# Expert phase: turning the gathered token rows with DMA transposes on the sync queue instead of TensorE transposes and VectorE copies

A Trainium2 kernel in raw Bass, reviewed for correctness before it was run.

## The reference

~~~python
import numpy as np
import jax
import jax.numpy as jnp
def _softmax(x, axis=-1):
    return jax.nn.softmax(x, axis=axis)
def _gelu(x):
    return jax.nn.gelu(x, approximate=True)
def _silu(x):
    return jax.nn.silu(x)
def _sigmoid(x):
    return jax.nn.sigmoid(x)
def _layernorm(x, axis=-1, eps=1e-05):
    m = jnp.mean(x, axis=axis, keepdims=True)
    v = jnp.var(x, axis=axis, keepdims=True)
    return (x - m) / jnp.sqrt(v + eps)
def _scatter_add(tgt, idx, src, axis=0):
    return tgt.at[idx].add(src)
def _segment_sum(src, seg, n):
    return jax.ops.segment_sum(src, seg, n)
kernel_name = 'mk_prb_d1_jaxref_r4_6372e9'
def setup_inputs(seed: int=0):
    np.random.seed(seed)
    _w = jnp.asarray
    def _L0_attn_setup():
        import jax, jax.numpy as jnp
        import numpy as np
        EMBED_DIM = 256
        NUM_HEADS = 16
        HEAD_DIM = EMBED_DIM // NUM_HEADS
        NUM_FEATS = 64
        YAT_EPS = 0.1
        BATCH = 4
        SEQ = 1024
        def _spherical_features(x, projection):
            x_norm = x / (jnp.linalg.norm(x, axis=-1, keepdims=True) + 1e-08)
            proj = jnp.einsum('bhsd,hfd->bhsf', x_norm, projection)
            return jax.nn.relu(proj) + YAT_EPS
        key = jax.random.key(seed)
        ks = jax.random.split(key, 6)
        s = 1.0 / np.sqrt(EMBED_DIM)
        return {'x': jax.random.normal(ks[0], (BATCH, SEQ, EMBED_DIM), jnp.float32), 'Wq': jax.random.normal(ks[1], (EMBED_DIM, EMBED_DIM), jnp.float32) * s, 'bq': jnp.zeros((EMBED_DIM,), jnp.float32), 'Wk': jax.random.normal(ks[2], (EMBED_DIM, EMBED_DIM), jnp.float32) * s, 'bk': jnp.zeros((EMBED_DIM,), jnp.float32), 'Wv': jax.random.normal(ks[3], (EMBED_DIM, EMBED_DIM), jnp.float32) * s, 'bv': jnp.zeros((EMBED_DIM,), jnp.float32), 'Wo': jax.random.normal(ks[4], (EMBED_DIM, EMBED_DIM), jnp.float32) * s, 'bo': jnp.zeros((EMBED_DIM,), jnp.float32), 'projection': jax.random.normal(ks[5], (NUM_HEADS, NUM_FEATS, HEAD_DIM), jnp.float32)}
    _L0_attn_in = _L0_attn_setup()
    def _L0_ffn_setup():
        import jax, jax.numpy as jnp
        import numpy as np
        NUM_EXPERTS = 8
        TOP_K = 2
        CAP_RATIO = 1.25
        INIT_STD = 0.02
        key = jax.random.key(seed)
        k1, k2, k3, k4 = jax.random.split(key, 4)
        B, T, H, F = (4, 512, 256, 1024)
        x = jax.random.normal(k1, (B, T, H), jnp.float32)
        router_w = jax.random.normal(k2, (NUM_EXPERTS, H), jnp.float32) * INIT_STD
        w1 = jax.random.normal(k3, (NUM_EXPERTS, H, F), jnp.float32) * INIT_STD
        w2 = jax.random.normal(k4, (NUM_EXPERTS, F, H), jnp.float32) * INIT_STD
        return {'x': x, 'router_w': router_w, 'w1': w1, 'w2': w2}
    _L0_ffn_in = _L0_ffn_setup()
    _d = {'L0_attn_x': _L0_attn_in['x'], 'L0_attn_Wq': _L0_attn_in['Wq'], 'L0_attn_bq': _L0_attn_in['bq'], 'L0_attn_Wk': _L0_attn_in['Wk'], 'L0_attn_bk': _L0_attn_in['bk'], 'L0_attn_Wv': _L0_attn_in['Wv'], 'L0_attn_bv': _L0_attn_in['bv'], 'L0_attn_Wo': _L0_attn_in['Wo'], 'L0_attn_bo': _L0_attn_in['bo'], 'L0_attn_projection': _L0_attn_in['projection'], 'L0_ffn_router_w': _L0_ffn_in['router_w'], 'L0_ffn_w1': _L0_ffn_in['w1'], 'L0_ffn_w2': _L0_ffn_in['w2']}
    _x0 = _d['L0_attn_x']
    _d['L0_attn_x'] = jax.random.normal(jax.random.fold_in(jax.random.key(seed), 1), (8, 1024, 256), dtype=_x0.dtype)
    del _x0
    return _d
def reference(L0_attn_x, L0_attn_Wq, L0_attn_bq, L0_attn_Wk, L0_attn_bk, L0_attn_Wv, L0_attn_bv, L0_attn_Wo, L0_attn_bo, L0_attn_projection, L0_ffn_router_w, L0_ffn_w1, L0_ffn_w2):
    def _L0_attn_ref(x, Wq, bq, Wk, bk, Wv, bv, Wo, bo, projection):
        import jax, jax.numpy as jnp
        import numpy as np
        EMBED_DIM = 256
        NUM_HEADS = 16
        HEAD_DIM = EMBED_DIM // NUM_HEADS
        NUM_FEATS = 64
        YAT_EPS = 0.1
        BATCH = 4
        SEQ = 1024
        def _spherical_features(x, projection):
            x_norm = x / (jnp.linalg.norm(x, axis=-1, keepdims=True) + 1e-08)
            proj = jnp.einsum('bhsd,hfd->bhsf', x_norm, projection)
            return jax.nn.relu(proj) + YAT_EPS
        b, s, _ = x.shape
        def heads(t):
            return jnp.transpose(t.reshape(b, s, NUM_HEADS, HEAD_DIM), (0, 2, 1, 3))
        Q = heads(x @ Wq + bq)
        K = heads(x @ Wk + bk)
        V = heads(x @ Wv + bv)
        Qp = _spherical_features(Q, projection)
        Kp = _spherical_features(K, projection)
        KV = jnp.einsum('bhsf,bhsd->bhfd', Kp, V)
        QKV = jnp.einsum('bhsf,bhfd->bhsd', Qp, KV)
        K_sum = jnp.sum(Kp, axis=2)
        normalizer = jnp.einsum('bhsf,bhf->bhs', Qp, K_sum)[..., None]
        normalizer = jnp.maximum(normalizer, 1e-06)
        out = QKV / normalizer
        out = jnp.transpose(out, (0, 2, 1, 3)).reshape(b, s, EMBED_DIM)
        return out @ Wo + bo
    def _L0_ffn_ref(x, router_w, w1, w2):
        import jax, jax.numpy as jnp
        import numpy as np
        NUM_EXPERTS = 8
        TOP_K = 2
        CAP_RATIO = 1.25
        INIT_STD = 0.02
        B, T, H = x.shape
        E, K = (NUM_EXPERTS, TOP_K)
        xf = x.reshape(-1, H)
        N = xf.shape[0]
        P = N * K
        capacity = int(CAP_RATio * N * K / E) + 1 if False else int(CAP_RATIO * N * K / E) + 1
        logits = xf @ router_w.T
        probs = jax.nn.softmax(logits, axis=-1)
        k_probs, k_idx = jax.lax.top_k(probs, K)
        k_probs = k_probs / jnp.sum(k_probs, axis=-1, keepdims=True)
        flat_e = k_idx.reshape(-1)
        onehot = jax.nn.one_hot(flat_e, E, dtype=jnp.int32)
        rank = jnp.take_along_axis(jnp.cumsum(onehot, axis=0) - 1, flat_e[:, None], axis=1)[:, 0]
        keep = rank < capacity
        slot = jnp.minimum(rank, capacity - 1)
        token_id = jnp.arange(P) // K
        dispatched = jnp.where(keep[:, None], xf[token_id], 0.0)
        buf = jnp.zeros((E, capacity, H), x.dtype).at[flat_e, slot].add(dispatched)
        h = jax.nn.silu(jnp.einsum('ech,ehf->ecf', buf, w1))
        out_buf = jnp.einsum('ecf,efh->ech', h, w2)
        pair_out = out_buf[flat_e, slot] * keep[:, None].astype(x.dtype)
        combined = jnp.sum(pair_out.reshape(N, K, H) * k_probs[..., None], axis=1)
        return combined.reshape(B, T, H) + x
    x = L0_attn_x
    xn = _layernorm(x, axis=-1)
    x = x + _L0_attn_ref(xn, L0_attn_Wq, L0_attn_bq, L0_attn_Wk, L0_attn_bk, L0_attn_Wv, L0_attn_bv, L0_attn_Wo, L0_attn_bo, L0_attn_projection) + _L0_ffn_ref(xn, L0_ffn_router_w, L0_ffn_w1, L0_ffn_w2)
    return x
_drawn_inputs = setup_inputs
def setup_inputs(seed=0):
    import zlib
    import numpy as np
    out = dict(_drawn_inputs(seed))
    spreads = {'L0_attn_bq': (0.0, 0.8),
     'L0_attn_bk': (0.0, 0.8),
     'L0_attn_bv': (0.0, 0.1),
     'L0_attn_bo': (0.0, 0.1)}
    factors = {'L0_attn_Wq': 5.889, 'L0_attn_Wk': 5.289, 'L0_attn_Wv': 2.89, 'L0_attn_projection': 8.0}
    for name, (base, spread) in spreads.items():
        noise = np.random.default_rng([zlib.crc32(name.encode()), seed]).standard_normal(out[name].shape)
        drawn = base * np.exp(spread * noise) if base else spread * noise
        out[name] = jnp.asarray(drawn.astype(out[name].dtype))
    for name, factor in factors.items():
        out[name] = (out[name] * factor).astype(out[name].dtype)
    return out
~~~

## The kernel before

This version passed the check below.

Parts that the change does not touch are left out, as marked.

~~~python
from contextlib import ExitStack
import concourse.bass as bass
from concourse import mybir
P = 128
B, S, D = 8, 1024, 256
H, HD, F = 16, 16, 64
E, TOPK, FF = 8, 2, 1024
N = B * S
CAP = int(1.25 * N * TOPK / E) + 1
NT = S // P
HT = NT // 2
HS = HT * P
KC = D // P
PAIRS = H // 2
KVW = 2 * (HD + 1)
WCOLS = 3 * D + E
TS = 256
MT = (N * TOPK + E * (TS - 1)) // TS
RROWS = -(-CAP // TS) * TS
TRASH = E * RROWS
DUMP = TRASH + TS
META_ROWS = DUMP + N * TOPK
GRP = 8
XR = 4
NG = -(-MT // GRP)
LASTG = MT - (NG - 1) * GRP
assert LASTG >= 5 and NG > 2
W_SCALE = 16.0
R_SCALE = 256.0
H_SCALE = 64.0
P_SCALE = 1.0 / 16.0
EPSF = 0.1 * P_SCALE
MAGIC = 1597463007.0
F32, F16, I32, U32 = mybir.dt.float32, mybir.dt.float16, mybir.dt.int32, mybir.dt.uint32
ALU = mybir.AluOpType
ACT = mybir.ActivationFunctionType
AX = mybir.AxisListType
PASSES = ((0, 0), (0, 1), (1, 0))
# ... lines 39 to 42 left out
BODY = (attn("rank", "vsum", "kvT") + prep("xT0", "xT1") + attn("cn", "ab0", "ab1", "ab2", "ab3") + prep("xT2", "xT3")
        + attn("oT0", "oT1", "ab4", "ab5", "ab6", "ab7") + prep("v0", "v1", "nrm0", "v2", "nrmT0", "v3")
        + attn("out0", "out1", "oT2", "oT3") + prep("v4", "v5") + attn("out2", "out3") + prep("v6", "nrm1", "v7", "nrmT1"))
PREP = [u for u in BODY if u[0] == "prep"]
TAIL = [u for u in BODY if u[0] == "attn"]
PLAN = {"first": PREP, "body": BODY, "tail": TAIL}
PER = {"prep": len(PREP), "attn": len(TAIL)}
NTH = {use: n + 1 for part in (PREP, TAIL) for n, use in enumerate(part)}
RANK_AT = {"body": 5, "tail": 2}
SMALL_BANKS = 3
BIG_BANKS = 4
assert len(BODY) % SMALL_BANKS == 0
ACT_READS = {"xT0", "xT1", "xT2", "xT3", "oT0", "oT1", "oT2", "oT3", "nrm0", "nrm1", "vsum", "cn"} | {f"v{t}" for t in range(NT)}
QK_USES, FEAT_USES, QF_USES = 2 * 4, 2 * NT + 2 * PAIRS, 2 * PAIRS
# ... lines 57 to 61 left out
def small_use(phase, use, b):
# ... lines 63 to 69 left out
    if phase == "first":
        return nth % SMALL_BANKS, None, None
    before = (PREP if isinstance(b, int) and b == 0 else BODY)[n - SMALL_BANKS]
    return nth % SMALL_BANKS, before, b if before[0] == "prep" else b - 1
class Chain:
# ... lines 75 to 88 left out
def moe_attention(nc, x, Wq, bq, Wk, bk, Wv, bv, Wo, bo, proj_t, router_t, w1, w2, out):
    xrows = x.rearrange("b s d -> (b s) d")
    orows = out.rearrange("b s d -> (b s) d")
    xs = nc.dram_tensor("xn_split", [N + P, 2 * D], F16, kind="Internal").ap()
    meta = nc.dram_tensor("slot_table", [META_ROWS, 2], I32, kind="Internal").ap()
    wsplit = nc.dram_tensor("experts_split", [E, P, 4, 2, 1024], F16, kind="Internal").ap()
    with ExitStack() as ctx:
        def sb(name, shape, dt):
            return ctx.enter_context(nc.sbuf_tensor(name, shape, dt))
        def sem(name):
            return ctx.enter_context(nc.semaphore(name))
        bank = [ctx.enter_context(nc.psum_tensor(f"bank{i}", [P, 512], F32)) for i in range(8)]
# ... lines 101 to 124 left out
        AREA = 16384 + 166528 + 2048
        EXPERT = 4 * 2 * 1024
# ... lines 127 to 143 left out
        xn = view([HT, D], F32)
        xhl = [view([HT, 2, D], F16) for _ in range(2)]
        xT = [view([2 * KC, HS], F16) for _ in range(2)]
        q32 = [view([HS], F32) for _ in range(3)]
        q_hl = [view([KC, 2, HS], F16) for _ in range(2)]
        k_hl = [view([KC, 2, HS], F16) for _ in range(2)]
        sq = view([2, KC, HS], F32)
        v32 = view([NT, D + E], F32)
# ... lines 152 to 154 left out
        rk = [view([KC, 512], F32) for _ in range(2)]
        rq = view([PAIRS, 2, HS], F16)
        kvt = view([256], F32)
        cs_b = view([H, HD + 1], F32)
        kvf = view([PAIRS, KVW], F32)
        kv_hl = view([2, PAIRS, KVW], F16)
        cn_b = view([H, HD + 1], F32)
        nT = view([HS], F32)
# ... lines 163 to 168 left out
        dn = view([HT, H], F32)
        o_hl = view([HT, 2, D], F16)
        oT = view([HT, 2 * KC, P], F16)
        osb = [view([2, D], F32) for _ in range(2)]
        w_raw = [view([1024], F32) for _ in range(2)]
        w_st = [view([2, 1024], F16) for _ in range(2)]
        bn = view([NT, 6], F32)
        mv = view([NT, 2], F32)
# ... lines 177 to 182 left out
        oh = view([2, NT, E], F32)
        m16 = view([NT + 1, E], F16)
        rank = view([NT, E], F32)
        rsel = view([2, NT, E], F32)
# ... lines 187 to 195 left out
        vtmp = view([4, D], F32)
        stage = rq.rearrange("p a b c -> p (a b c)").bitcast(F32)
        raw_w = stage[:, 0:KC * WCOLS].rearrange("p (k n) -> p k n", k=KC)
        raw_o = stage[:, KC * WCOLS:KC * (WCOLS + D)].rearrange("p (k n) -> p k n", k=KC)
        raw_p = stage[:, KC * (WCOLS + D):KC * (WCOLS + D + 512)].rearrange("p (m n) -> p m n", m=KC)
        bv_row = stage[0:1, KC * (WCOLS + D + 512):KC * (WCOLS + D + 512) + D]
        clear = rk[0].rearrange("p a b -> p (a b)").bitcast(I32)[:, 0:2 * DUMP // P]
        zero_rows = rk[1].rearrange("p a b -> p (a b)").bitcast(F16)[:, 0:2 * D]
        tok_i = v32.bitcast(I32)[:, 0, 0:NT]
        dump_i = oh.bitcast(I32)[:, :, 0, :]
        we = area[:, 0:E * EXPERT // 2].bitcast(F16)
        cursor[0] = E * EXPERT // 2
        moe_xT = [view([2 * KC, TS], F16) for _ in range(2)]
        h32 = [view([2, TS], F32) for _ in range(4)]
        hT = [view([FF // P, 2, TS], F16) for _ in range(2)]
        y_sb = [view([2, D], F32) for _ in range(2)]
        weights_loaded = sem("weights_loaded")
        bias_split, bias_placed = sem("bias_split"), sem("bias_placed")
        proj_zeroed = sem("proj_zeroed")
        proj_loaded = sem("proj_loaded")
        consts_ready = sem("consts_ready")
        w_ready = sem("w_ready")
        x_plus_xn = sem("x_plus_xn")
        zero_stored = sem("zero_stored")
        norm_guess = sem("norm_guess")
# ... lines 221 to 254 left out
        meta_stored = sem("meta_stored")
        o_ready, o_high = sem("o_ready"), sem("o_high")
        o_split = sem("o_split")
        out_stored = [sem(f"out_stored{i}") for i in range(2)]
        w_in = [sem(f"w_in{i}") for i in range(2)]
        w_scaled, w_hi, w_lo = sem("w_scaled"), sem("w_hi"), sem("w_lo")
        w_out = [sem(f"w_out{i}") for i in range(2)]
        dve_prep, dve_attn, dve_table = sem("dve_prep"), sem("dve_attn"), sem("dve_table")
        tab_ready = sem("tab_ready")
        experts_in = sem("experts_in")
        meta_in = sem("meta_in")
        rows_in = [sem(f"rows_in{i}") for i in range(2)]
        mx_filled, mx_read = sem("mx_filled"), sem("mx_read")
        mh_filled, mh_silu = sem("mh_filled"), sem("mh_silu")
        mh_split = sem("mh_split")
        mh_step = sem("mh_step")
        my_filled, my_read = sem("my_filled"), sem("my_read")
        added = sem("added")
        block = ctx.enter_context(nc.Block())
        def small_ap(phase, part, name, b, eng=None):
            i, before, bb = small_use(phase, (part, name), b)
            if eng is not None and before is not None:
                eng.wait_ge(read[before[0], reader(before[1])], reads(before, bb))
            return small[i]
        def nth(part, name, b):
            return b * PER[part] + NTH[(part, name)]
        def wait_read(eng, part, name, b, wait=None):
            (wait or (lambda e, s_, v_: e.wait_ge(s_, v_)))(eng, read[part, reader(name)], reads((part, name), b))
        def f16(a):
            return a[:, :].bitcast(F16)
        def rows(ap, first, count):
            return ap[bass.ds(first, count), :]
        def hold(eng, s, value):
            if isinstance(value, int):
                eng.wait_ge(s, value)
                return
# ... lines 291 to 296 left out
        def w_load(sp, e, c):
# ... lines 298 to 303 left out
            if c >= 2:
                hold(sp, w_lo, e * 4 + c - 1)
            sp.dma_start(dst, src).then_inc(w_in[c % 2], 16)
        def w_store(sp, e, c):
            dst = ws_rows[bass.ds(e * P, P), c, :]
            hold(sp, w_lo, e * 4 + c + 1)
            sp.dma_start(dst, w_st[c % 2].rearrange("p h n -> p (h n)")).then_inc(w_out[c % 2], 16)
        def x_load(sp, b, half):
            src = xrows[bass.ds(b * S + half * HS, HS), :].rearrange("(t p) d -> p t d", p=P)
            hold(sp, resid_ready, (b - 1) * 2 + half + 1)
            sp.dma_start(x_in[half], src).then_inc(x_loaded[half], 16)
        def xs_store(sp, b, half):
            dst = xs[bass.ds(b * S + half * HS, HS), :].rearrange("(t p) n -> p t n", p=P)
            hold(sp, xl_split, b * 2 + half + 1)
            sp.dma_start(dst, xhl[half].rearrange("p t h n -> p t (h n)")).then_inc(xs_stored[half], 16)
        def out_store(sp, b, k):
            dst = orows[bass.ds(b * S + k * 2 * P, 2 * P), :].rearrange("(t p) d -> p t d", p=P)
            wait_read(sp, "attn", f"out{k}", b, hold)
            sp.dma_start(dst, osb[k % 2]).then_inc(out_stored[k % 2], 16)
        def sp_turn(sp, b, phase, x_next=True):
# ... lines 324 to 334 left out
            w_store(sp, b, 2)
            if body:
                w_load(sp, b + 1, 0)
            if body and x_next:
                x_load(sp, b + 2, 0)
            out_store(sp, b, 2)
            out_store(sp, b, 3)
            if body and x_next:
                x_load(sp, b + 2, 1)
            w_store(sp, b, 3)
            if body:
                w_load(sp, b + 1, 1)
        @block.sync
        def _(sp):
            for half in range(2):
                sp.dma_start(x_in[half], xrows[half * HS:(half + 1) * HS, :].rearrange("(t p) d -> p t d", p=P)) \
                    .then_inc(x_loaded[half], 16)
            for n, w in enumerate((Wq, Wk, Wv)):
                sp.dma_start(raw_w[:, :, n * D:(n + 1) * D], w.rearrange("(k p) n -> p k n", p=P)).then_inc(weights_loaded, 16)
            sp.dma_start(raw_w[:, :, 3 * D:], router_t.rearrange("(k p) n -> p k n", p=P)).then_inc(weights_loaded, 16)
            sp.dma_start(raw_o, Wo.rearrange("(k p) n -> p k n", p=P)).then_inc(weights_loaded, 16)
            sp.dma_start(bv_row, bv.rearrange("(a n) -> a n", a=1)).then_inc(weights_loaded, 16)
            sp.dma_start(bo_b[:, :], bo.rearrange("(a n) -> a n", a=1).broadcast_to([P, D])).then_inc(weights_loaded, 16)
            for n, v_ in enumerate((bq, bk)):
                sp.dma_start(bqk[:, n, :], v_.rearrange("(k p) -> p k", p=P),
                             allow_slow_non_contiguous=True).then_inc(weights_loaded, 16)
            sp.wait_ge(proj_zeroed, 1)
# ... lines 362 to 375 left out
            sp_turn(sp, 0, "body")
            with sp.Fori(1, B - 2) as b:
                sp_turn(sp, b, "body")
            sp_turn(sp, B - 2, "body", x_next=False)
# ... lines 380 to 383 left out
                    sp_turn(sp, B - 1, "tail")
                    for n in range(2):
                        sp.wait_ge(w_out[n], 16 * 2 * E)
                    wait_read(sp, "attn", "out3", B - 1)
                    for n in range(2):
                        sp.wait_ge(out_stored[n], 16 * 2 * B)
                    sp.wait_ge(meta_stored, 16 * TOPK * NT * B)
                    sp.wait_ge(tab_ready, 1)
                if e > 0:
                    sp.wait_ge(experts_in, 16 * e)
                sp.dma_start(we[:, e * EXPERT:(e + 1) * EXPERT],
                             wsplit[e].rearrange("p c h n -> p (c h n)")).then_inc(experts_in, 16)
            sp.wait_ge(experts_in, 16 * E)
        def w_high(act, e, c, first=False):
            hold(act, w_in[c % 2], (e * 2 + c // 2 + 1) * 16)
            if not (first and c < 2):
                hold(act, w_out[c % 2], (e * 2 + c // 2) * 16)
            nc.scalar.activation(w_raw[c % 2], w_raw[c % 2], ACT.Copy, scale=R_SCALE).then_inc(w_scaled, 1)
            hold(act, w_scaled, e * 4 + c + 1)
            nc.scalar.activation(w_st[c % 2][:, 0, :], w_raw[c % 2], ACT.Copy).then_inc(w_hi, 1)
        def qk_read_half(act, b, half, n0=0, n1=4):
            for n in range(n0, n1):
                t = half * 4 + n
                side, m = n // 2, n % 2
                act.wait_ge(qk_filled, b * QK_USES + t + 1)
                held = half * 4 + (0, -2, -1, 1)[n]
                if held > 0:
                    act.wait_ge(qk_split, b * QK_USES + held)
                elif not isinstance(b, int) or b > 0:
                    act.wait_ge(qk_split, (b - 1) * QK_USES + QK_USES + held)
                nc.scalar.activation(q32[n % 3], big[n % BIG_BANKS][:, :], ACT.Identity, bias=bqk[:, side, m:m + 1],
# ... lines 415 to 417 left out
        def k_relu(act, b, t):
            for m in range(KC):
                n = t * KC + m
                act.wait_ge(feat_filled, b * FEAT_USES + n + 1)
                if m == 0 and t >= 2:
                    act.wait_ge(kv_tile_done, b * NT + t - 1)
                nc.scalar.activation(rk[t % 2][:, m, :], big[n % BIG_BANKS][:, :], ACT.Relu).then_inc(feat_relu, 1)
# ... lines 425 to 432 left out
        def xn_high(act, b, half, first=False):
            if not first:
                hold(act, xs_stored[half], b * 16)
            act.wait_ge(xn_ready, b * 2 + half + 1)
            nc.scalar.copy(xhl[half][:, :, 0, :], xn).then_inc(xn_split, 1)
        def xT_copy(act, phase, b, half):
            for j in range(2):
                src = f16(take(act, phase, "prep", f"xT{2 * half + j}", b)).rearrange("p (t c q) -> p c t q", t=2, c=4)
                dst = xT[half].rearrange("p c (t q) -> p c t q", q=P)[:, :, 2 * j:2 * j + 2, :]
                nc.scalar.copy(dst, src).then_inc(prep_taken, 1)
# ... lines 443 to 453 left out
        def oT_copy(act, phase, b, half):
            for j in range(2):
                src = f16(take(act, phase, "attn", f"oT{2 * half + j}", b)).rearrange("p (t c q) -> p t c q", t=2, c=4)
                nc.scalar.copy(oT[:, 2 * j:2 * j + 2], src).then_inc(attn_taken, 1)
        def act_turn(act, b, phase, first=False):
# ... lines 459 to 513 left out
        def silu(act, t, u, first):
            for j in range(4):
                act.wait_ge(mh_filled, t * 4 + j + 1)
                if not first:
                    act.wait_ge(mh_split, t * 4 + j - 3)
                nc.scalar.activation(h32[j].rearrange("p a b -> p (a b)"), big[j][:, :], ACT.Silu,
                                     scale=1.0 / R_SCALE).then_inc(mh_silu, 1)
        def y_scale(act, t, u, first):
# ... lines 522 to 525 left out
            for a in range(2):
                nc.scalar.activation(y_sb[u % 2][:, a, :], yb[:, a * D:(a + 1) * D], ACT.Copy,
                                     scale=mt[:, u % GRP, a, 1:2].bitcast(F32)).then_inc(my_read, 1)
        @block.scalar
        def _(act):
# ... lines 531 to 552 left out
            for n in range(2):
                act.wait_ge(out_stored[n], 16 * 2 * B)
                act.wait_ge(w_out[n], 16 * 2 * E)
            def group(g, first=False, last=False):
                for u in range(LASTG if last else GRP):
                    silu(act, g * GRP + u, u, first and u == 0)
# ... lines 559 to 676 left out
        def o_project(pe, phase, b, half):
            for j in range(2):
                dst = small_ap(phase, "attn", f"out{2 * half + j}", b, pe)
                wait_read(pe, "attn", f"oT{2 * half + j}", b)
                for tl in range(2):
                    for i, (ol, wl) in enumerate(PASSES):
                        for m in range(KC):
                            mm = nc.tensor.matmul(dst[:, tl * D:(tl + 1) * D], oT[:, 2 * j + tl, ol * KC + m, :],
                                                  wo_hl[:, wl, m, :], start=(i == 0 and m == 0), stop=(i == 2 and m == KC - 1))
                mm.then_inc(attn_filled, 1)
        def count_ranks(pe, phase, b):
            dst = small_ap(phase, "attn", "rank", b, pe)
            pe.wait_ge(masks_ready, b + 1)
            m16f = m16.rearrange("p t e -> p (t e)")
            nc.tensor.matmul(dst[:, 0:(NT + 1) * E], tri[:, :], m16f, start=True, stop=False, skip_group_check=True)
            for s in range(1, NT + 1):
                mm = nc.tensor.matmul(dst[:, s * E:(NT + 1) * E], ones16[:, :], m16f[:, 0:(NT + 1 - s) * E],
                                      start=False, stop=(s == NT), skip_group_check=True)
            mm.then_inc(attn_filled, 1)
        def pe_turn(pe, b, phase):
# ... lines 697 to 704 left out
            pe.wait_ge(vsum_ready, b + 1)
            nc.tensor.matmul(dst[:, 0:H * (HD + 1)], cfeat[:, :], vsum.rearrange("p h d -> p (h d)"),
                             start=True, stop=True).then_inc(attn_filled, 1)
            kv_sum(pe, b, NT - 1)
# ... lines 709 to 711 left out
            for m in range(KC):
                mm = nc.tensor.transpose(dst[:, m * P:(m + 1) * P], kvt[:, m * P:(m + 1) * P], ident32[:, :])
            mm.then_inc(attn_filled, 1)
            q_features(pe, b, 0, 2, PAIRS)
# ... lines 716 to 718 left out
            pe.wait_ge(kvf_ready, b + 1)
            nc.tensor.matmul(dst[:, 0:PAIRS * KVW], cfeat[:, :], kvf.rearrange("p a c -> p (a c)"),
                             start=True, stop=True).then_inc(attn_filled, 1)
            for t in range(HT - 1):
# ... lines 723 to 742 left out
        def v_and_squares(pe, phase, b, half, attended=None):
            v_project(pe, phase, b, half * HT)
            v_project(pe, phase, b, half * HT + 1)
            if attended is not None:
                o_project(pe, phase, attended, 1)
            if half == 0:
                square_sums(pe, phase, b, half)
                v_project(pe, phase, b, 2)
                square_turn(pe, phase, b, half)
                v_project(pe, phase, b, 3)
            else:
                v_project(pe, phase, b, HT + 2)
                square_sums(pe, phase, b, half)
                v_project(pe, phase, b, HT + 3)
                square_turn(pe, phase, b, half)
        def rows_transpose(pe, g, u):
            dst = f16(bank[u % 2]).rearrange("p (c q) -> p c q", c=2 * KC)
            pe.wait_ge(rows_in[u % 2], (g * (GRP // 2) + u // 2 + 1) * 32)
            for a in range(2):
                for c in range(2 * KC):
                    mm = nc.tensor.transpose(dst[:, c, a * P:(a + 1) * P], xg[:, u % XR, a, c * P:(c + 1) * P], ident16[:, :])
            mm.then_inc(mx_filled, 1)
        def hidden(pe, t, u, first):
            e = pe.value_load(tab[0:1, 0, bass.ds(t, 1)], min_val=0, max_val=E - 1)
            hold(pe, experts_in, e * 16 + 16)
            pe.wait_ge(mx_read, t + 1)
            for j in range(4):
                if not first:
                    pe.wait_ge(mh_silu, t * 4 + j - 3)
                for i2 in range(2):
                    c = 2 * j + i2
                    for i, (wl, xl) in enumerate(PASSES):
                        for k in range(KC):
                            mm = nc.tensor.matmul(
                                big[j][:, i2 * TS:(i2 + 1) * TS],
                                we[:, bass.ds(e * EXPERT + (k * 2048 + wl * 1024 + c * P), P)],
                                moe_xT[u % 2][:, xl * KC + k, :], start=(i == 0 and k == 0), stop=(i == 2 and k == KC - 1))
                mm.then_inc(mh_filled, 1)
        def expert_out(pe, t, u, first):
            e = pe.value_load(tab[0:1, 0, bass.ds(t, 1)], min_val=0, max_val=E - 1)
            pe.wait_ge(mh_split, t * 4 + 4)
            if not first:
                pe.wait_ge(my_read, t * 2 - 2)
            yb = bank[6 + u % 2]
            for a in range(2):
                for c in range(FF // P):
                    for i, (hl, wl) in enumerate(PASSES):
                        off = (2 + c // 4) * 2048 + wl * 1024 + (c % 4) * D
                        mm = nc.tensor.matmul(yb[:, a * D:(a + 1) * D], hT[u % 2][:, c, hl, a * P:(a + 1) * P],
                                              we[:, bass.ds(e * EXPERT + off, D)],
                                              start=(c == 0 and i == 0), stop=(c == FF // P - 1 and i == 2))
            mm.then_inc(my_filled, 1)
        @block.tensor
        def _(pe):
            pe.wait_ge(pool_first, 19)
# ... lines 798 to 803 left out
            qk_project(pe, 0, 1, True)
            v_and_squares(pe, "first", 0, 1)
            pe.wait_ge(consts_ready, 1)
            pe_turn(pe, 0, "body")
            with pe.Fori(1, B - 1) as b:
                pe_turn(pe, b, "body")
            pe_turn(pe, B - 1, "tail")
            wait_read(pe, "attn", "out3", B - 1)
            pe.wait_ge(tab_ready, 1)
            def group(g, first=False, last=False):
                for u in range(LASTG if last else GRP):
                    t = g * GRP + u
                    hidden(pe, t, u, first and u == 0)
                    if not (last and u == LASTG - 1):
                        rows_transpose(pe, g, u + 1)
                    if not (first and u == 0):
                        expert_out(pe, t - 1, u - 1 + GRP, first and u <= 2)
            rows_transpose(pe, 0, 0)
            group(0, first=True)
            with pe.Fori(1, NG - 1) as g:
                group(g)
            group(NG - 1, last=True)
            expert_out(pe, MT - 1, LASTG - 1, False)
        def w_low(pool, e, c):
            hold(pool, w_hi, e * 4 + c + 1)
            nc.gpsimd.tensor_tensor(w_st[c % 2][:, 1, :], w_raw[c % 2], w_st[c % 2][:, 0, :], ALU.subtract).then_inc(w_lo, 1)
        def x_low(pool, b, half):
            hold(pool, xn_split, b * 2 + half + 1)
            nc.gpsimd.tensor_tensor(xhl[half][:, :, 1, :], xn, xhl[half][:, :, 0, :], ALU.subtract).then_inc(xl_split, 1)
            nc.gpsimd.tensor_tensor(x_in[half], x_in[half], xn, ALU.add).then_inc(x_plus_xn, 1)
        def resid_sum(pool, b, half, first=False):
            if not first:
                wait_read(pool, "attn", f"out{2 * half + 1}", b - 1, hold)
            hold(pool, x_plus_xn, b * 2 + half + 1)
            nc.gpsimd.tensor_tensor(resid[:, half * HT:(half + 1) * HT, :], x_in[half],
                                    bo_b[:, :].rearrange("p (a d) -> p a d", a=1).broadcast_to([P, HT, D]),
                                    ALU.add).then_inc(resid_ready, 1)
        def v_total(pool, b):
            wait_read(pool, "prep", "v7", b, hold)
            nc.gpsimd.tensor_tensor(vtmp, v32[:, 0:4, 0:D], v32[:, 4:8, 0:D], ALU.add).then_inc(pool_prep, 1)
            hold(pool, pool_prep, b * 2 + 1)
            nc.gpsimd.tensor_tensor(vtmp[:, 0:2, :], vtmp[:, 0:2, :], vtmp[:, 2:4, :], ALU.add).then_inc(pool_prep, 1)
            hold(pool, pool_prep, b * 2 + 2)
            nc.gpsimd.tensor_tensor(vsum[:, :, 0:HD], vtmp[:, 0, :].rearrange("p (h d) -> p h d", h=H),
                                    vtmp[:, 1, :].rearrange("p (h d) -> p h d", h=H), ALU.add).then_inc(vsum_ready, 1)
        def norm_refine(pool, b, half):
            g = nc.gpsimd
            steps = [(b * 2 + half) * 13]
            def link(ins, apart=False):
                ins.then_inc(pool_norm, 1)
                steps[0] += 1
                if apart:
                    hold(pool, pool_norm, steps[0])
                else:
                    pool.wait_ge(pool_norm, steps[0])
            hold(pool, norm_guess, b * 2 + half + 1)
            for _ in range(3):
                link(g.tensor_tensor(nu, nsq, ny, ALU.mult))
# ... lines 862 to 866 left out
        def scatter(pool, b):
            hold(pool, slots_ready, b + 1)
            for k in range(TOPK):
                for t in range(NT):
# ... lines 871 to 893 left out
        def _(pool):
# ... lines 895 to 900 left out
            g.memset(clear.rearrange("p (a c) -> p a c", c=2)[:, :, 0:1], N).then_inc(slots_cleared, 1)
            ch.step(g.memset(ident16[:, :], 0.0))
            ch.step(g.memset(ident32[:, :], 0.0))
            ch.step(g.memset(tri[:, :], 1.0))
# ... lines 905 to 908 left out
            ch.wait()
            for m in (ident16, ident32):
                ch.step(g.affine_select(out=m[:, :], in_=m[:, :], compare_op=ALU.not_equal, fill=1.0, base=0,
                                        pattern=[[-1, P]], channel_multiplier=1))
# ... lines 913 to 933 left out
            pool_turn(pool, 0, "body")
            with pool.Fori(1, B - 1) as b:
                pool_turn(pool, b, "body")
            pool_turn(pool, B - 1, "tail")
            pool.wait_ge(tab_ready, 1)
            pool.wait_ge(meta_stored, 16 * TOPK * NT * B)
            pool.wait_ge(zero_stored, 16)
            for n in range(2):
                pool.wait_ge(xs_stored[n], 16 * B)
            last_row = pool.to_reg(N - 1)
            def meta_load(t, u):
                row = pool.value_load(tab[0:1, 1, bass.ds(t, 1)], min_val=0, max_val=TRASH)
                src = meta[bass.ds(row, TS), :].rearrange("(a p) c -> p a c", p=P)
                pool.dma_start(mt[:, u % GRP, :, :], src).then_inc(meta_in, 16)
            def gather(t, u):
                if not isinstance(t, int) or t >= 4:
                    hold(pool, meta_in, t * 16 + 16)
                for a in range(2):
                    nc.gpsimd.indirect_dma_start(xg[:, u % XR, a, :], None, xs,
                                                 bass.IndirectOffsetOnAxis(mt[:, u % GRP, a, 0:1], 0)).then_inc(rows_in[u % 2], 16)
            def add_out(t, u):
                hold(pool, my_read, t * 2 + 2)
                for a in range(2):
                    nc.gpsimd.indirect_dma_start(orows, bass.IndirectOffsetOnAxis(mt[:, u % GRP, a, 0:1], 0),
                                                 y_sb[u % 2][:, a, :], None, bounds_check=last_row, oob_is_err=False,
                                                 compute_op=ALU.add).then_inc(added, 16)
            def group(g, first=False, last=False):
                for u in range(LASTG if last else GRP):
                    t = g * GRP + u
                    if not (last and u >= LASTG - 3):
                        hold(pool, mx_filled, t + 2)
                        gather(t + 3, u + 3)
                    if not (first and u == 0):
                        hold(pool, added, t * 32)
                    if not (last and u >= LASTG - 4):
                        meta_load(t + 4, u + 4)
                    if first and u == 0:
                        for n in range(2):
                            pool.wait_ge(out_stored[n], 16 * 2 * B)
                    add_out(t, u)
            for t in range(4):
                meta_load(t, t)
            pool.wait_ge(meta_in, 16 * 4)
            gather(0, 0)
            gather(1, 1)
            pool.wait_ge(mx_filled, 1)
            gather(2, 2)
            group(0, first=True)
            with pool.Fori(1, NG - 1) as gg:
                group(gg)
            group(NG - 1, last=True)
            pool.wait_ge(added, 32 * MT)
        v = nc.vector
        def rsqrt_guess(ch, y, a, u, ready=None):
            ch.link(v.tensor_scalar(u.bitcast(I32), a.bitcast(I32), 1, None, ALU.arith_shift_right))
            ins = v.tensor_scalar(y.bitcast(I32), u.bitcast(I32), -1.0, MAGIC, ALU.mult, ALU.add)
            if ready is None:
                ch.link(ins)
            else:
# ... lines 993 to 1000 left out
        def row_sums(dve, b):
            for half in range(2):
                hold(dve, x_loaded[half], (b + 1) * 16)
            for t in range(NT):
                chp.step(v.bn_stats(bn[:, t, :], x_in[t // HT][:, t % HT, :]))
            hold(dve, dve_prep, chp.base + chp.n)
            for t in range(NT):
                chp.step(v.bn_aggr(mv[:, t, :], bn[:, t, :]))
# ... lines 1009 to 1012 left out
        def normalise_rows(dve, b, half, first=False):
            if not (first and half == 0):
                dve.wait_ge(x_plus_xn, b * 2 + half)
            for t in range(HT):
# ... lines 1017 to 1047 left out
        def choose(dve, b):
            wait_read(dve, "prep", "v7", b, hold)
            lg = v32[:, :, D:]
            for t in range(NT):
# ... lines 1052 to 1193 left out
        def tile_table(dve):
            K = RROWS // TS
# ... lines 1196 to 1213 left out
            ch.link(v.tensor_scalar(cnt, carry[0:1, :], float(CAP), None, ALU.min))
            ch.link(v.tensor_scalar(ue[:, 0:K], iota_f[:, 0:K], float(TS), None, ALU.mult))
            ch.link(v.tensor_tensor(over, cnt.unsqueeze(2).broadcast_to([1, E, K]),
                                    ue[:, 0:K].unsqueeze(1).broadcast_to([1, E, K]), ALU.is_gt))
# ... lines 1218 to 1220 left out
            ch.link(v.tensor_tensor(upto, upto, tiles.unsqueeze(1).broadcast_to([1, E, E]), ALU.mult))
            ch.link(v.tensor_reduce(used, upto, AX.X, ALU.add))
            ch.link(v.tensor_tensor(past, iota_f[:, 0:MT].unsqueeze(2).broadcast_to([1, MT, E]),
                                    used.unsqueeze(1).broadcast_to([1, MT, E]), ALU.is_ge))
            ch.link(v.tensor_reduce(ex, past, AX.X, ALU.add))
            ch.link(v.tensor_tensor(pt, past, tiles.unsqueeze(1).broadcast_to([1, MT, E]), ALU.mult))
            ch.link(v.tensor_reduce(ue, pt, AX.X, ALU.add))
            ch.link(v.tensor_tensor(ue, iota_f[:, 0:MT], ue, ALU.subtract))
            ch.link(v.tensor_scalar(ue, ue, float(TS), None, ALU.mult))
            ch.link(v.scalar_tensor_tensor(ue, ex, float(RROWS), ue, ALU.mult, ALU.add))
            ch.link(v.tensor_scalar(tab[:, 1, :], ue, float(TRASH), None, ALU.min))
            v.tensor_scalar(tab[:, 0, :], ex, float(E - 1), None, ALU.min).then_inc(tab_ready, 1)
        def rows_copy(dve, t, u):
            dve.wait_ge(mx_filled, t + 1)
            v.tensor_copy(moe_xT[u % 2].rearrange("p c q -> p (c q)"), f16(bank[u % 2])).then_inc(mx_read, 1)
        def hidden_split(dve, t, u):
            for j in range(4):
                dve.wait_ge(mh_silu, t * 4 + j + 1)
                v.tensor_scalar(hT[u % 2][:, 2 * j:2 * j + 2, 0, :], h32[j], H_SCALE, None, ALU.mult).then_inc(mh_step, 1)
                dve.wait_ge(mh_step, t * 4 + j + 1)
                v.scalar_tensor_tensor(hT[u % 2][:, 2 * j:2 * j + 2, 1, :], h32[j], H_SCALE, hT[u % 2][:, 2 * j:2 * j + 2, 0, :],
                                       ALU.mult, ALU.subtract).then_inc(mh_split, 1)
        @block.vector
        def _(dve):
            ch = Chain(dve_first, 0)
            ch.start(dve, 0)
            v.memset(raw_p, 0.0).then_inc(proj_zeroed, 1)
# ... lines 1248 to 1284 left out
                    v_over_norm(dve, 0, 0, chp)
                norms(dve, "first", 0, half)
            chp.end()
            dve_turn(dve, 0, "body", first=True)
            with dve.Fori(1, B - 1) as b:
                dve_turn(dve, b, "body")
            dve_turn(dve, B - 1, "tail")
            wait_read(dve, "attn", "out3", B - 1)
            def group(g, last=False):
                for u in range(LASTG if last else GRP):
                    t = g * GRP + u
                    hidden_split(dve, t, u)
                    if not (last and u == LASTG - 1):
                        rows_copy(dve, t + 1, u + 1)
            rows_copy(dve, 0, 0)
            for n in range(2):
                dve.wait_ge(out_stored[n], 16 * 2 * B)
                dve.wait_ge(w_out[n], 16 * 2 * E)
            with dve.Fori(0, NG - 1) as g:
                group(g)
            group(NG - 1, last=True)
def kernel(**inputs):
    import numpy as _np
    import concourse.bacc as _bacc
    from concourse import mybir as _mybir
    from concourse.bass_utils import run_bass_kernel_spmd as _run
    layout = {
        "x": inputs["L0_attn_x"], "Wq": inputs["L0_attn_Wq"], "bq": inputs["L0_attn_bq"], "Wk": inputs["L0_attn_Wk"],
# ... lines 1313 to 1319 left out
    for name, value in layout.items():
        a = _np.ascontiguousarray(value)
        arrays[f"in_{name}_dram"] = a
        args.append(nc.dram_tensor(f"in_{name}_dram", a.shape, _mybir.dt.from_np(a.dtype), kind="ExternalInput").ap())
    args.append(nc.dram_tensor("out_0_dram", (B, S, D), _mybir.dt.float32, kind="ExternalOutput").ap())
# ... lines 1325 to 1328 left out
~~~

## The change

The change takes the transposes of gathered rows off TensorE and the PSUM evacuation off VectorE. The sync engine now issues two crossbar transposes per tile, from `xg` straight into `moe_xT`, which becomes a ring of `XT = 4` slots. New semaphores `rows_turned[0..3]` tell TensorE that a tile is ready and tell the Pool queue that a gather slot is free. The first turns are interleaved with the expert weight loads, so that the expert phase starts early and the matmul stream stays dense.

~~~diff
--- before.py
+++ after.py
@@ -21,8 +21,9 @@
 DUMP = TRASH + TS
 META_ROWS = DUMP + N * TOPK
 GRP = 8
 XR = 4
+XT = 4
 NG = -(-MT // GRP)
 LASTG = MT - (NG - 1) * GRP
 assert LASTG >= 5 and NG > 2
 W_SCALE = 16.0
@@ -204,9 +205,9 @@
         tok_i = v32.bitcast(I32)[:, 0, 0:NT]
         dump_i = oh.bitcast(I32)[:, :, 0, :]
         we = area[:, 0:E * EXPERT // 2].bitcast(F16)
         cursor[0] = E * EXPERT // 2
-        moe_xT = [view([2 * KC, TS], F16) for _ in range(2)]
+        moe_xT = [view([2 * KC, TS], F16) for _ in range(XT)]
         h32 = [view([2, TS], F32) for _ in range(4)]
         hT = [view([FF // P, 2, TS], F16) for _ in range(2)]
         y_sb = [view([2, D], F32) for _ in range(2)]
         weights_loaded = sem("weights_loaded")
@@ -263,9 +264,9 @@
         tab_ready = sem("tab_ready")
         experts_in = sem("experts_in")
         meta_in = sem("meta_in")
         rows_in = [sem(f"rows_in{i}") for i in range(2)]
-        mx_filled, mx_read = sem("mx_filled"), sem("mx_read")
+        rows_turned = [sem(f"rows_turned{i}") for i in range(XT)]
         mh_filled, mh_silu = sem("mh_filled"), sem("mh_silu")
         mh_split = sem("mh_split")
         mh_step = sem("mh_step")
         my_filled, my_read = sem("my_filled"), sem("my_read")
@@ -343,8 +344,14 @@
                 x_load(sp, b + 2, 1)
             w_store(sp, b, 3)
             if body:
                 w_load(sp, b + 1, 1)
+        def rows_turn(sp, t, g, u):
+            hold(sp, rows_in[u % 2], (g * (GRP // 2) + u // 2 + 1) * 32)
+            if not (isinstance(t, int) and t < XT):
+                hold(sp, mh_filled, (t - XT) * 4 + 4)
+            for a in range(2):
+                sp.dma_start_transpose(moe_xT[u % XT][:, :, a * P:(a + 1) * P], xg[:, u % XR, a, :]).then_inc(rows_turned[u % XT], 16)
         @block.sync
         def _(sp):
             for half in range(2):
                 sp.dma_start(x_in[half], xrows[half * HS:(half + 1) * HS, :].rearrange("(t p) d -> p t d", p=P)) \
@@ -392,9 +399,17 @@
                 if e > 0:
                     sp.wait_ge(experts_in, 16 * e)
                 sp.dma_start(we[:, e * EXPERT:(e + 1) * EXPERT],
                              wsplit[e].rearrange("p c h n -> p (c h n)")).then_inc(experts_in, 16)
+                if e > 0:
+                    rows_turn(sp, e - 1, 0, e - 1)
             sp.wait_ge(experts_in, 16 * E)
+            rows_turn(sp, GRP - 1, 0, GRP - 1)
+            with sp.Fori(1, NG - 1) as g:
+                for u in range(GRP):
+                    rows_turn(sp, g * GRP + u, g, u)
+            for u in range(LASTG):
+                rows_turn(sp, (NG - 1) * GRP + u, NG - 1, u)
         def w_high(act, e, c, first=False):
             hold(act, w_in[c % 2], (e * 2 + c // 2 + 1) * 16)
             if not (first and c < 2):
                 hold(act, w_out[c % 2], (e * 2 + c // 2) * 16)
@@ -754,19 +769,12 @@
                 v_project(pe, phase, b, HT + 2)
                 square_sums(pe, phase, b, half)
                 v_project(pe, phase, b, HT + 3)
                 square_turn(pe, phase, b, half)
-        def rows_transpose(pe, g, u):
-            dst = f16(bank[u % 2]).rearrange("p (c q) -> p c q", c=2 * KC)
-            pe.wait_ge(rows_in[u % 2], (g * (GRP // 2) + u // 2 + 1) * 32)
-            for a in range(2):
-                for c in range(2 * KC):
-                    mm = nc.tensor.transpose(dst[:, c, a * P:(a + 1) * P], xg[:, u % XR, a, c * P:(c + 1) * P], ident16[:, :])
-            mm.then_inc(mx_filled, 1)
-        def hidden(pe, t, u, first):
+        def hidden(pe, t, g, u, first):
             e = pe.value_load(tab[0:1, 0, bass.ds(t, 1)], min_val=0, max_val=E - 1)
             hold(pe, experts_in, e * 16 + 16)
-            pe.wait_ge(mx_read, t + 1)
+            pe.wait_ge(rows_turned[u % XT], (g * (GRP // XT) + u // XT + 1) * 32)
             for j in range(4):
                 if not first:
                     pe.wait_ge(mh_silu, t * 4 + j - 3)
                 for i2 in range(2):
@@ -775,9 +783,9 @@
                         for k in range(KC):
                             mm = nc.tensor.matmul(
                                 big[j][:, i2 * TS:(i2 + 1) * TS],
                                 we[:, bass.ds(e * EXPERT + (k * 2048 + wl * 1024 + c * P), P)],
-                                moe_xT[u % 2][:, xl * KC + k, :], start=(i == 0 and k == 0), stop=(i == 2 and k == KC - 1))
+                                moe_xT[u % XT][:, xl * KC + k, :], start=(i == 0 and k == 0), stop=(i == 2 and k == KC - 1))
                 mm.then_inc(mh_filled, 1)
         def expert_out(pe, t, u, first):
             e = pe.value_load(tab[0:1, 0, bass.ds(t, 1)], min_val=0, max_val=E - 1)
             pe.wait_ge(mh_split, t * 4 + 4)
@@ -812,14 +820,11 @@
             pe.wait_ge(tab_ready, 1)
             def group(g, first=False, last=False):
                 for u in range(LASTG if last else GRP):
                     t = g * GRP + u
-                    hidden(pe, t, u, first and u == 0)
-                    if not (last and u == LASTG - 1):
-                        rows_transpose(pe, g, u + 1)
+                    hidden(pe, t, g, u, first and u == 0)
                     if not (first and u == 0):
                         expert_out(pe, t - 1, u - 1 + GRP, first and u <= 2)
-            rows_transpose(pe, 0, 0)
             group(0, first=True)
             with pe.Fori(1, NG - 1) as g:
                 group(g)
             group(NG - 1, last=True)
@@ -944,9 +949,12 @@
             def meta_load(t, u):
                 row = pool.value_load(tab[0:1, 1, bass.ds(t, 1)], min_val=0, max_val=TRASH)
                 src = meta[bass.ds(row, TS), :].rearrange("(a p) c -> p a c", p=P)
                 pool.dma_start(mt[:, u % GRP, :, :], src).then_inc(meta_in, 16)
-            def gather(t, u):
+            def gather(t, g, u):
+                if not (isinstance(t, int) and t < XR):
+                    v_ = g * (GRP // XT) + (u - XR) // XT + 1
+                    hold(pool, rows_turned[u % XT], v_ * 32)
                 if not isinstance(t, int) or t >= 4:
                     hold(pool, meta_in, t * 16 + 16)
                 for a in range(2):
                     nc.gpsimd.indirect_dma_start(xg[:, u % XR, a, :], None, xs,
@@ -960,10 +968,9 @@
             def group(g, first=False, last=False):
                 for u in range(LASTG if last else GRP):
                     t = g * GRP + u
                     if not (last and u >= LASTG - 3):
-                        hold(pool, mx_filled, t + 2)
-                        gather(t + 3, u + 3)
+                        gather(t + 3, g, u + 3)
                     if not (first and u == 0):
                         hold(pool, added, t * 32)
                     if not (last and u >= LASTG - 4):
                         meta_load(t + 4, u + 4)
@@ -973,12 +980,10 @@
                     add_out(t, u)
             for t in range(4):
                 meta_load(t, t)
             pool.wait_ge(meta_in, 16 * 4)
-            gather(0, 0)
-            gather(1, 1)
-            pool.wait_ge(mx_filled, 1)
-            gather(2, 2)
+            for t in range(3):
+                gather(t, 0, t)
             group(0, first=True)
             with pool.Fori(1, NG - 1) as gg:
                 group(gg)
             group(NG - 1, last=True)
@@ -1229,11 +1234,8 @@
             ch.link(v.tensor_scalar(ue, ue, float(TS), None, ALU.mult))
             ch.link(v.scalar_tensor_tensor(ue, ex, float(RROWS), ue, ALU.mult, ALU.add))
             ch.link(v.tensor_scalar(tab[:, 1, :], ue, float(TRASH), None, ALU.min))
             v.tensor_scalar(tab[:, 0, :], ex, float(E - 1), None, ALU.min).then_inc(tab_ready, 1)
-        def rows_copy(dve, t, u):
-            dve.wait_ge(mx_filled, t + 1)
-            v.tensor_copy(moe_xT[u % 2].rearrange("p c q -> p (c q)"), f16(bank[u % 2])).then_inc(mx_read, 1)
         def hidden_split(dve, t, u):
             for j in range(4):
                 dve.wait_ge(mh_silu, t * 4 + j + 1)
                 v.tensor_scalar(hT[u % 2][:, 2 * j:2 * j + 2, 0, :], h32[j], H_SCALE, None, ALU.mult).then_inc(mh_step, 1)
@@ -1293,11 +1295,8 @@
             def group(g, last=False):
                 for u in range(LASTG if last else GRP):
                     t = g * GRP + u
                     hidden_split(dve, t, u)
-                    if not (last and u == LASTG - 1):
-                        rows_copy(dve, t + 1, u + 1)
-            rows_copy(dve, 0, 0)
             for n in range(2):
                 dve.wait_ge(out_stored[n], 16 * 2 * B)
                 dve.wait_ge(w_out[n], 16 * 2 * E)
             with dve.Fori(0, NG - 1) as g:
~~~

## The check

The check is the build for the chip, then a run in the instruction-level simulator with its race detector on. The run must end, and the outputs must be finite and agree with the reference within bounds. The ways it can end:

A. it passes
B. a data race: two accesses to the same memory (SBUF, PSUM or DRAM) that nothing orders, a PSUM bank conflict among them
C. a semaphore race: a wait that different increments can meet, or an increment or clear that is not ordered with a wait and can change what the wait sees
D. deadlock or hang: instructions wait on each other for ever, whether the build finds the cycle, the simulator stops, or the run times out
E. NaN or inf turns up in an output or on the way
F. wrong values: finite, but they differ from the reference by more than the check allows
G. a read of memory that was never written or still holds another tile's data, or an access out of bounds
H. the build refuses the kernel: no space, an operand or instruction that the hardware rules do not allow, or a check of the builder such as low-precision accumulation
I. the chip stops the program with an error

## The review, before the run

The numbers are MT = 71 tiles, NG = 9, LASTG = 7, GRP = 8 and XR = XT = 4. Each tile has two gathers and two turns, so each adds 32 to its semaphore.

**`rows_turned[u % XT]`.** Tile T = 8g + u needs (T//4 + 1)·32. `hidden` waits for `(g * (GRP // XT) + u // XT + 1) * 32`, which is the same. In `gather`, `v_ = g * (GRP // XT) + (u - XR) // XT + 1` names tile T-4. For u = 3 the floor gives -1, so v_ = 2g, which is right. Turn T+4 cannot add early, because its rows are gathered only after Pool has passed the wait for turn T. Its slot also needs `mh_filled` from hidden(T). Safe.

**`moe_xT` reuse.** `hold(sp, mh_filled, (t - XT) * 4 + 4)` means all four groups of hidden(T-4) have ended. Safe.

**`xg` reuse.** gather(T) waits until tile T-4 has been turned. Safe for the bytes being overwritten.

**`rows_in[u % 2]`.** There are still only two semaphores, chosen by parity, so tiles T and T+2 share one. The old code ran `hold(pool, mx_filled, t + 2)` before gather(t+3). That meant tile t+1, of the same parity, had already been waited for and transposed. It is stricter than a ring of four slots needs, so it was also protecting the semaphore. The old prologue likewise had `pool.wait_ge(mx_filled, 1)` before gather(2).

Both waits are gone. The prologue is now `for t in range(3): gather(t, 0, t)`, and gather skips its wait for t < XR. Tiles 0 and 2 therefore put four DMAs of 16 in flight on `rows_in[0]`, with nothing between them. SP waits in `rows_turn` for `rows_in[0]` ≥ 32. One DMA of tile 0 plus one of tile 2 reaches 32 while half of tile 0 may still be missing. Partial per-engine increments can mix in the same way.

gather(3) follows at u = 0 of group 0, also unguarded, so tiles 1 and 3 do the same on `rows_in[1]`. In steady state, gather(T+2) waits for turn T-2, and by Pool's program order for `my_read` of tile T-2. By PE order that reaches at most hidden(T-1). Nothing waits for SP to have consumed tile T's count.

The Trainium skill's page "DMA: Bandwidth & Descriptors" warns of exactly this: two DMAs in flight on one semaphore let a wait pass early. It also says DMAs on one queue are not ordered in completion. The other streams in view avoid it: in the groups `meta_in` is waited before the next `meta_load` (the prologue's four loads are waited for as a total, `16 * 4`), `experts_in` before the next load, and `added` before the next `add_out`.

**Deadlock.** rows_turn(4) sits after the load of expert 5. It needs gather(4), hence add_out(0), expert_out(0) and hidden(1). With near-balanced routing, tile 1 belongs to expert 0, which is already loaded. rows_turn(5) and rows_turn(6) need hidden(2) and hidden(3), likewise served. No cycle.

**Space.** `moe_xT` grows by 4096 bytes. The expert area ends at 131072 + 8192 + 8192 + 16384 + 4096 = 167936 bytes, below `AREA` = 184960 if that counts bytes. The shifted `h32`, `hT` and `y_sb` are written only after hidden(0). That is ordered behind `out_stored`, `w_out`, `meta_stored`, `tab_ready` and `xs_stored`.

**Transpose operands.** They are 2-byte, 128 partitions, SBUF destination, on a hardware-DGE queue, with column offsets of 256 bytes. Only SP issues transposes, so there is one stream. `[128, 512]` to `[128, 4, 128]` matches the old layout if the builder places blocks in the middle dimension. This is a small build or value risk.

**PSUM.** Banks 0 and 1 lose their expert-phase transpose user. The hidden and output banks keep their waits.

**Numerics.** The transpose moves the same fp16 bits, so nothing changes.

The place that deserves the least trust is the `rows_in` pair, now that Pool may run a same-parity gather ahead of SP's wait. A race detector should object at the first tiles, as a semaphore race rather than a plain data race.

Chances: A 6%, B 9%, C 73%, D 2%, E 0%, F 3%, G 1%, H 5%, I 1%.

Forecast: C

## The result

The version failed with a semaphore race.

~~~text
SemaphoreRace: SP (I-337) waits for semaphore $167 rows_in0 >= 32, which can be met by Pool (I-14670) (incremented it to 16), Pool (I-14673) (incremented it to 32) and also by Pool (I-14682) (incremented it to 48), Pool (I-14685) (incremented it to 64): on hardware the wait may pass after either.
~~~

## The repair

A later version passed the same check. Against the failing version:

~~~diff
--- before.py
+++ after.py
@@ -258,19 +258,19 @@
         o_split = sem("o_split")
         out_stored = [sem(f"out_stored{i}") for i in range(2)]
         w_in = [sem(f"w_in{i}") for i in range(2)]
         w_scaled, w_hi, w_lo = sem("w_scaled"), sem("w_hi"), sem("w_lo")
         w_out = [sem(f"w_out{i}") for i in range(2)]
         dve_prep, dve_attn, dve_table = sem("dve_prep"), sem("dve_attn"), sem("dve_table")
         tab_ready = sem("tab_ready")
         experts_in = sem("experts_in")
         meta_in = sem("meta_in")
-        rows_in = [sem(f"rows_in{i}") for i in range(2)]
+        rows_in = [sem(f"rows_in{i}") for i in range(XR)]
         rows_turned = [sem(f"rows_turned{i}") for i in range(XT)]
         mh_filled, mh_silu = sem("mh_filled"), sem("mh_silu")
         mh_split = sem("mh_split")
         mh_step = sem("mh_step")
         my_filled, my_read = sem("my_filled"), sem("my_read")
         added = sem("added")
         block = ctx.enter_context(nc.Block())
         def small_ap(phase, part, name, b, eng=None):
             i, before, bb = small_use(phase, (part, name), b)
@@ -340,19 +340,19 @@
                 x_load(sp, b + 2, 0)
             out_store(sp, b, 2)
             out_store(sp, b, 3)
             if body and x_next:
                 x_load(sp, b + 2, 1)
             w_store(sp, b, 3)
             if body:
                 w_load(sp, b + 1, 1)
         def rows_turn(sp, t, g, u):
-            hold(sp, rows_in[u % 2], (g * (GRP // 2) + u // 2 + 1) * 32)
+            hold(sp, rows_in[u % XR], (g * (GRP // XR) + u // XR + 1) * 32)
             if not (isinstance(t, int) and t < XT):
                 hold(sp, mh_filled, (t - XT) * 4 + 4)
             for a in range(2):
                 sp.dma_start_transpose(moe_xT[u % XT][:, :, a * P:(a + 1) * P], xg[:, u % XR, a, :]).then_inc(rows_turned[u % XT], 16)
         @block.sync
         def _(sp):
             for half in range(2):
                 sp.dma_start(x_in[half], xrows[half * HS:(half + 1) * HS, :].rearrange("(t p) d -> p t d", p=P)) \
                     .then_inc(x_loaded[half], 16)
@@ -952,19 +952,19 @@
                 pool.dma_start(mt[:, u % GRP, :, :], src).then_inc(meta_in, 16)
             def gather(t, g, u):
                 if not (isinstance(t, int) and t < XR):
                     v_ = g * (GRP // XT) + (u - XR) // XT + 1
                     hold(pool, rows_turned[u % XT], v_ * 32)
                 if not isinstance(t, int) or t >= 4:
                     hold(pool, meta_in, t * 16 + 16)
                 for a in range(2):
                     nc.gpsimd.indirect_dma_start(xg[:, u % XR, a, :], None, xs,
-                                                 bass.IndirectOffsetOnAxis(mt[:, u % GRP, a, 0:1], 0)).then_inc(rows_in[u % 2], 16)
+                                                 bass.IndirectOffsetOnAxis(mt[:, u % GRP, a, 0:1], 0)).then_inc(rows_in[u % XR], 16)
             def add_out(t, u):
                 hold(pool, my_read, t * 2 + 2)
                 for a in range(2):
                     nc.gpsimd.indirect_dma_start(orows, bass.IndirectOffsetOnAxis(mt[:, u % GRP, a, 0:1], 0),
                                                  y_sb[u % 2][:, a, :], None, bounds_check=last_row, oob_is_err=False,
                                                  compute_op=ALU.add).then_inc(added, 16)
             def group(g, first=False, last=False):
                 for u in range(LASTG if last else GRP):
                     t = g * GRP + u
~~~

## Which parts matter

Each of these was run through the same check:

- only the part of the repair at lines 267 to 267 (from `rows_in = [sem(f"rows_in{i}") for i in range(2)]`) of the failing version: failed with a semaphore race, as before
- only the part of the repair at lines 349 to 349 (from `hold(sp, rows_in[u % 2], (g * (GRP // 2) + u // 2 + 1) * 32)`) of the failing version: was refused by the build ("IndexError: list index out of range /   line 1324, in kernel: moe_attention(nc, *args) /   line 354, in moe_attention: @block.sync")
- only the part of the repair at lines 961 to 961 (from `bass.IndirectOffsetOnAxis(mt[:, u % GRP, a, 0:1], 0)).then_inc(rows_in`) of the failing version: was refused by the build ("IndexError: list index out of range /   line 1324, in kernel: moe_attention(nc, *args) /   line 898, in moe_attention: @block.gpsimd")
- the repair without its part at lines 267 to 267 (from `rows_in = [sem(f"rows_in{i}") for i in range(2)]`) of the failing version: was refused by the build ("IndexError: list index out of range /   line 1324, in kernel: moe_attention(nc, *args) /   line 354, in moe_attention: @block.sync")
- the repair without its part at lines 349 to 349 (from `hold(sp, rows_in[u % 2], (g * (GRP // 2) + u // 2 + 1) * 32)`) of the failing version: deadlocked ("DeadlockException: Deadlock detected! / simulate(): machine quiescent with 7 timeline(s) still parked — deadlock: /   core 0 I-1330: parked on SemWait { wait: SyncWait { sync_type: semaphore, id: 175, ant_name: Some("mh_filled"), wait_mode: sem_ge_imm, wait_value: Some(17), wait_reg: None }, receive_overhead_ns: 4 }")
- the repair without its part at lines 961 to 961 (from `bass.IndirectOffsetOnAxis(mt[:, u % GRP, a, 0:1], 0)).then_inc(rows_in`) of the failing version: failed with a semaphore race, as before

## Why

**The fault.** Tiles of one parity share one semaphore. `gather` ends in `.then_inc(rows_in[u % 2], 16)`, twice per tile. `rows_turn` waits with `hold(sp, rows_in[u % 2], (g * (GRP // 2) + u // 2 + 1) * 32)`.

That is sound if SP has passed its wait for tile T before gather(T+2) can increment. The old code ensured this on the consumer's side, through PE. In the loop, `hold(pool, mx_filled, t + 2)` stood before gather(t+3), so tile t+1, of the same parity, had already been waited for and transposed. In the prologue, `pool.wait_ge(mx_filled, 1)` stood before gather(2).

The change deleted both. The replacement wait on `rows_turned` protects a ring of four `xg` slots: gather(T+4) waits for turn T. It is skipped for t < `XR`, and later it still lets gather(T+2) run before SP has waited for tile T.

**How the message arises.** The prologue is `for t in range(3): gather(t, 0, t)`. On `rows_in[0]`, gather(0) accounts for the increments to 16 and 32, and gather(2) for those to 48 and 64. Nothing orders gather(2) behind SP's wait. A wait for 32 on `rows_in[0]` occurs only at g = 0, u = 0, which is `rows_turn` for tile 0. Any DMA increments that sum to 32 can satisfy it, so half of tile 0 may still be in flight when tile 2's increments fill the count.

**What removes it.** The repair has three coupled lines: four semaphores in the list, `rows_in[u % XR]` at the increment, and `rows_in[u % XR]` with `(g * (GRP // XR) + u // XR + 1) * 32` at the wait.

The next gather on the same semaphore is then gather(T+4). It waits on `rows_turned` for tile T, and the transposes that raise that count are issued by SP after its `rows_in` wait. Within one tile, both gathers must finish to reach the next multiple of 32. This is a cure and not a silenced check, because no later tile's increments can now help to meet a wait.

**The runs of parts.** No line suffices alone.
- The longer list alone still indexes by parity, and the race stays.
- Either index line without the longer list ends in "list index out of range".
- Without the increment line, gathers 0 and 2 still share `rows_in[0]`, and the race stays.
- Without the wait line, the run deadlocks on counts.

The deadlock can be counted out. Tile 4's turn waits for `rows_in[0]` ≥ 96, which needs gathers 0, 4 and 8. In Pool's order `add_out` of tile 3 (trip u = 3) comes before gather(8) (trip u = 5). In PE's order hidden(4) comes before `expert_out` of tile 3. So:
- SP's turn 4 waits for gather(8).
- Pool waits at `add_out(3)` for PE's `expert_out(3)`.
- PE waits in hidden(4) for turn 4.

The printed wait, `mh_filled` ≥ 17, matches `silu` of tile 4, j = 0 (4·4 + 0 + 1). The message as shown gives only that one of seven parked timelines, so the cycle itself is inferred.

**Unrelated lines.** The transposes, the larger `moe_xT`, the `mh_filled` hold and the `rows_turned` counts are unchanged in the version that passed.

**Not settled.** The tool reported one wait. By the count above, later tiles have the same overlap, but no message shows it. Restoring Pool waits for turn 0 before gather(2) and for turn t+1 before gather(t+3), with two semaphores kept, should also order it (not run).

## On a chip

Yes, harm is possible: SP could transpose `xg` slot 0 before tile 0's rows have all landed, and stale or old data would enter `moe_xT` with no error. This rests on the Trainium skill's page "DMA: Bandwidth & Descriptors", which says that a wait can pass early when two in-flight DMAs share a semaphore and reports stale partitions seen on trn2. No run of this kernel on a chip is shown.

## The review in hindsight

The review was right, and it named the pair of tiles that the tool reported. The deciding step was to ask what the deleted wait had done beyond its visible purpose: "It is stricter than a ring of four slots needs, so it was also protecting the semaphore." It then put numbers on the prologue: "One DMA of tile 0 plus one of tile 2 reaches 32 while half of tile 0 may still be missing."

Judging the `xg` slots and the `rows_in` counts separately is what exposed the fault. The bytes were safe from early overwriting under the new `rows_turned` wait, while the semaphore, shared at distance two, was not. Treating the four-slot guard as covering both would have hidden it.

The review also separated this from a data race and predicted that the detector would object at the first tiles, which it did. No real flaw shows in the part that decided the forecast.

## What to carry to other kernels

When a change moves a consumer to another engine or loosens a producer's wait, list everything that the old wait ordered: the buffer slots and also the semaphore counts. Compare the reuse distance of each semaphore with the run-ahead that the new wait allows; here the semaphores repeated every two tiles and the buffer every four. Give each in-flight slot its own semaphore, check that the producer's next increment of it is ordered behind the consumer's wait, and change the list, the increment's index, and the wait's index and value together. The runs show that every partial set of the repair's three lines races, fails to build or deadlocks.
